# A change to a kernel

A Trainium2 kernel in Tile for eight cores. Each change is traced through the code before it is run; then its result is given, and at the end why.

## The inputs

From the reference program:

~~~python
kernel_name = 'mk_seq_preln_d2_jaxref_r8_d6b3ec'
~~~

The reference program's inputs, by name, type and shape, before any split over the cores:

~~~text
L0_attn_x: bfloat16 [2, 1024, 128]
L0_attn_Wq: bfloat16 [16, 64, 128]
L0_attn_bq: bfloat16 [16, 64]
L0_attn_Wk: bfloat16 [16, 64, 128]
L0_attn_bk: bfloat16 [16, 64]
L0_attn_Wv: bfloat16 [16, 64, 128]
L0_attn_bv: bfloat16 [16, 64]
L0_attn_proj: bfloat16 [1024, 128]
L0_ffn_W: bfloat16 [128, 128]
L0_ffn_Wp: bfloat16 [32, 128]
L0_ffn_bp: bfloat16 [32]
L0_ffn_sim: bfloat16 [32, 4]
L0_ffn_temp: bfloat16 [1]
L0_ffn_Wd0: bfloat16 [1, 128]
L0_ffn_Wu0: bfloat16 [128, 1]
L0_ffn_Wd1: bfloat16 [2, 128]
L0_ffn_Wu1: bfloat16 [128, 2]
L0_ffn_Wd2: bfloat16 [4, 128]
L0_ffn_Wu2: bfloat16 [128, 4]
L0_ffn_Wd3: bfloat16 [8, 128]
L0_ffn_Wu3: bfloat16 [128, 8]
L1_attn_W_k: bfloat16 [128, 128]
L1_attn_W_v: bfloat16 [128, 128]
L1_attn_W_o: bfloat16 [128, 128]
L1_ffn_Wr1: bfloat16 [128, 32]
L1_ffn_br1: bfloat16 [32]
L1_ffn_Wr2: bfloat16 [32, 8]
L1_ffn_br2: bfloat16 [8]
L1_ffn_Ws1: bfloat16 [128, 512]
L1_ffn_bs1: bfloat16 [512]
L1_ffn_Ws2: bfloat16 [512, 128]
L1_ffn_bs2: bfloat16 [128]
L1_ffn_We1: bfloat16 [8, 128, 512]
L1_ffn_be1: bfloat16 [8, 512]
L1_ffn_We2: bfloat16 [8, 512, 128]
L1_ffn_be2: bfloat16 [8, 128]
~~~

## The kernel

This version passes the check below. Parts that the changes do not touch are left out, as marked.

~~~python
import numpy as np
from contextlib import ExitStack
import concourse.bass as bass
from concourse import mybir
from concourse.masks import make_identity
F32 = mybir.dt.float32
BF16 = mybir.dt.bfloat16
F16 = mybir.dt.float16
ACTF = mybir.ActivationFunctionType
ALU = mybir.AluOpType
AX = mybir.AxisListType
EPS = 1e-5
GROUPS = [list(range(8))]
def input_shard_spec():
    heads = ("core_b", "hbm")
    return {
        "L0_attn_x": ("core_a", None, None),
        "L0_attn_Wq": (heads, None, None),
        "L0_attn_Wk": (heads, None, None),
        "L0_attn_Wv": (heads, None, None),
        "L0_attn_bq": (heads, None),
        "L0_attn_bv": (heads, None),
    }
class _Once:
    def __init__(self, pool):
        self.pool, self.tiles = pool, {}
    def tile(self, shape, dt, name):
        if name not in self.tiles:
            self.tiles[name] = self.pool.tile(shape, dt, name=name)
        return self.tiles[name]
def kernel(tc, ins, outs):
    with ExitStack() as ctx:
        _kernel(ctx, tc, ins, outs)
def _kernel(ctx, tc, ins, outs):
    nc = tc.nc
    out = outs[0]
    sb = _Once(ctx.enter_context(tc.tile_pool(name="sb", bufs=1)))
    psS = ctx.enter_context(tc.tile_pool(name="psS", bufs=2, space=bass.MemoryType.PSUM))
    psZ = ctx.enter_context(tc.tile_pool(name="psZ", bufs=1, space=bass.MemoryType.PSUM))
    psM = ctx.enter_context(tc.tile_pool(name="psM", bufs=2, space=bass.MemoryType.PSUM))
    pP = ctx.enter_context(tc.tile_pool(name="pP", bufs=6))
    nc.scalar.preload_act_table_set("natural_log_exp_and_others")
    def after(inst, earlier):
        tc.add_manual_dep(inst.ins, earlier.ins.name,
                          mybir.DependencyInfo(mybir.DependencyClass.NoSync, mybir.DependencyReason.DATA), reason="order")
    def sps(shape, dt=F32):
        return psS.tile(shape, dt, name="s_ps", tag="s")
    def mps(shape, dt=F32):
        return psM.tile(shape, dt, name="m_ps", tag="m")
    x = ins["L0_attn_x"]
    xb = sb.tile([128, 8, 128], BF16, name="xb")
# ... lines 52 to 54 left out
    pj = sb.tile([128, 16, 128], BF16, name="pj")
    wqkv = sb.tile([128, 3, 2, 128], BF16, name="wqkv")
    for i, nme in enumerate(("Wq", "Wk", "Wv")):
        nc.sync.dma_start(out=wqkv[:, i], in_=ins["L0_attn_" + nme][:, :, :].rearrange("(a two) d e -> (two d) a e", two=2))
    bqT = sb.tile([128, 2], BF16, name="bqT")
    with nc.allow_non_contiguous_dma(reason="small"):
        nc.sync.dma_start(out=bqT[:], in_=ins["L0_attn_bq"][:, :].rearrange("(a two) d -> (two d) a", two=2))
    bvT = sb.tile([128, 2], BF16, name="bvT")
# ... lines 63 to 65 left out
    wb1 = sb.tile([128, 128], BF16, name="wb1")
    nc.sync.dma_start(out=wb1[:], in_=ins["L0_ffn_W"][:, :])
    wb2 = sb.tile([64, 128], BF16, name="wb2")
    wu = sb.tile([128, 32], BF16, name="wu")
# ... lines 70 to 72 left out
    ident = sb.tile([128, 128], BF16, name="ident")
    make_identity(nc, ident[:])
    identh = sb.tile([128, 128], F16, name="identh")
# ... lines 76 to 80 left out
    sim = sb.tile([32, 4], BF16, name="sim")
    bp = sb.tile([32, 1], BF16, name="bp")
    temp = sb.tile([32, 1], BF16, name="temp")
    bpb = sb.tile([128, 32], BF16, name="bpb")
# ... lines 85 to 91 left out
    xo = sb.tile([128, 2, 128], BF16, name="xo")
    xov = x[0, bass.ds((pid_sp % 4) * 256, 256), :].rearrange("(h u) d -> h u d", h=4)
    for j in range(2):
        for a in range(2):
            nc.sync.dma_start(out=xo[64 * j + 32 * a:64 * j + 32 * a + 32, 0, :], in_=xov[2 * a + j, 0:32])
            for m in range(2):
                r0 = 64 * m + 32 * j + 16 * a
                nc.sync.dma_start(out=xo[r0:r0 + 16, 1, :], in_=xov[2 * a + j, 32 + 16 * m:48 + 16 * m])
    wc = sb.tile([128, 3, 128], BF16, name="wc")
    for i, nme in enumerate(("L1_attn_W_k", "L1_attn_W_v", "L1_attn_W_o")):
        nc.sync.dma_start(out=wc[:, i, :], in_=ins[nme][:, :])
    wkc = sb.tile([16, 128], BF16, name="wkc")
    nc.sync.dma_start(out=wkc[:], in_=ins["L1_attn_W_k"][bass.ds(pid_sp * 16, 16), :])
    w1 = sb.tile([128, 9, 512], BF16, name="w1")
    w1b = sb.tile([128, 9, 512], BF16, name="w1b")
    w2 = sb.tile([128, 9, 4, 128], BF16, name="w2")
# ... lines 108 to 111 left out
    wr1 = sb.tile([128, 32], BF16, name="wr1")
    wr1b = sb.tile([128, 32], BF16, name="wr1b")
    nc.sync.dma_start(out=wr1[:], in_=ins["L1_ffn_Wr1"][:, :])
    nc.sync.dma_start(out=wr1b[:], in_=ins["L1_ffn_Wr1"][127, :].partition_broadcast(128))
    wr2 = sb.tile([33, 8], BF16, name="wr2")
    nc.sync.dma_start(out=wr2[0:32, :], in_=ins["L1_ffn_Wr2"][:, :])
    nc.sync.dma_start(out=wr2[32:33, :], in_=ins["L1_ffn_br2"][:].unsqueeze(0))
    b2 = sb.tile([9, 128], BF16, name="b2")
# ... lines 120 to 123 left out
    nmask = sb.tile([128, 128], BF16, name="nmask")
# ... lines 125 to 127 left out
    epsc = sb.tile([128, 1], F32, name="epsc")
    nc.vector.memset(epsc[:], EPS)
    V = sb.tile([128, 8, 4, 65], F16, name="V")
    nc.gpsimd.memset(V[:, :, :, 64:65], 1.0)
    bdm = sb.tile([128, 128], BF16, name="bdm")
# ... lines 133 to 138 left out
    ones32 = sb.tile([32, 32], F32, name="ones32")
    nc.gpsimd.memset(ones32[:], 1.0)
    KA = sb.tile([128, 32, 32], BF16, name="KA")
    QA = sb.tile([128, 32, 32], BF16, name="QA")
    KT = sb.tile([128, 1024], BF16, name="KT")
    QTz = [sb.tile([128, 1024], BF16, name=f"QTz{g}") for g in range(4)]
# ... lines 145 to 150 left out
    perm = sb.tile([128, 2, 256], F32, name="perm")
    nc.gpsimd.memset(perm[:], 0.0)
    permv = perm[:].rearrange("p k (a j u) -> p k j a u", a=2, j=2)
    for j in range(2):
        nc.gpsimd.tensor_copy(out=permv[:, 0, j, :, 0:32], in_=ident[:, 64 * j:64 * j + 64].rearrange("p (a u) -> p a u", a=2))
        for m in range(2):
            nc.gpsimd.tensor_copy(out=permv[:, 1, j, :, 32 + 16 * m:48 + 16 * m],
                                  in_=ident[:, 64 * m + 32 * j:64 * m + 32 * j + 32].rearrange("p (a u) -> p a u", a=2))
    def rstd_act(rs, var):
        nc.scalar.activation(rs, var, ACTF.Ln, bias=epsc[:])
        return nc.scalar.activation(rs, rs, ACTF.Exp, scale=-0.5)
    rs_exp = [None, None]
    xn = sb.tile([128, 8, 128], F16, name="xn")
    xnT = sb.tile([128, 1024], F16, name="xnT")
    A16 = sb.tile([128, 2, 2, 128], F16, name="A16")
    cb = sb.tile([128, 2, 2], F32, name="cb")
    wvT = sb.tile([128, 256], BF16, name="wvT")
    qT = [sb.tile([128, 1024], F16, name=f"qT{h}") for h in range(4)]
    x1 = [sb.tile([128, 128], F32, name=f"x1_{k}") for k in range(2)]
    zn = [sb.tile([128, 8, 2, 64], F16, name=f"zn{a}") for a in range(2)]
    bvf = sb.tile([128, 2], F32, name="bvf")
    nc.gpsimd.tensor_copy(out=bvf[:], in_=bvT[:])
    zs2 = [sb.tile([128, n], F16, name=f"zs{m}") for m, n in enumerate((1024, 512, 512))]
    dens = sb.tile([128, 4, 8], F32, name="dens")
    warm = sb.tile([128, 512], BF16, name="warm")
    nc.vector.memset(warm[:], 0.0)
    w_ps = psZ.tile([128, 512], F32, name="w_ps", tag="z1")
# ... lines 178 to 180 left out
    def a_ln(q):
        st = sb.tile([128, 4, 6], F32, name=f"stA{q}")
        mv = sb.tile([128, 4, 2], F32, name=f"mvA{q}")
        rs = sb.tile([128, 4], F32, name=f"rsA{q}")
        nm = sb.tile([128, 4], F32, name=f"nmA{q}")
# ... lines 186 to 201 left out
    def a_transpose(q):
        t_ps = mps([128, 512], F16)
        for k in range(4):
            nc.tensor.transpose(t_ps[:, 128 * k:128 * (k + 1)], xn[:, 4 * q + k, :], identh[:])
        if q == 0:
            xT0[0] = nc.vector.tensor_copy(out=xnT[:, 0:512], in_=t_ps[:])
        else:
            nc.scalar.copy(out=xnT[:, 512:1024], in_=t_ps[:])
# ... lines 210 to 223 left out
    def a_wv():
        wv_ps = mps([128, 256], BF16)
        for a in range(2):
            nc.tensor.transpose(wv_ps[:, 128 * a:128 * a + 128], wqkv[:, 2, a, :], ident[:])
        nc.vector.tensor_copy(out=wvT[:], in_=wv_ps[:])
    def make_q(h, o, act):
        q_ps = mps([128, 512])
        sl = slice(512 * o, 512 * o + 512)
        nc.tensor.matmul(q_ps[:], lhsT=A16[:, h % 2, h // 2, :], rhs=xnT[:, sl], start=True, stop=True)
        c = cb[:, h % 2, h // 2:h // 2 + 1]
        if act:
            nc.scalar.activation(qT[h][:, sl], q_ps[:], ACTF.Identity, bias=c)
        else:
            nc.vector.tensor_scalar(out=qT[h][:, sl], in0=q_ps[:], scalar1=c, scalar2=None, op0=ALU.add)
    def make_v(k2):
        v_ps = mps([128, 2, 256])
        for o in range(2):
            nc.tensor.matmul(v_ps[:, o, :], lhsT=xnT[:, 256 * k2 + 128 * o:256 * k2 + 128 * o + 128], rhs=wvT[:],
                             start=True, stop=True)
        dst = V[:, 2 * k2:2 * k2 + 2, :, 0:64]
        src = v_ps[:].rearrange("p o (h d) -> p o h d", h=4)
        if k2 % 2 == 0:
            nc.scalar.copy(out=dst, in_=src)
        else:
            nc.vector.tensor_copy(out=dst, in_=src)
    NB = [(0, 4), (4, 2), (6, 2)]
    CH = [(0, slice(0, 128)), (1, slice(0, 64)), (1, slice(64, 128))]
    PIECES = [[[(0, 0, 4, 0), (1, 1, 4, 512), (3, 3, 4, 896)], [(2, 2, 4, 0)]],
              [[(i, 4, 6, 256 * i) for i in range(4)], [(4, 4, 6, 0), (5, 5, 6, 256)]],
              [[(i, 6, 8, 256 * i) for i in range(4)], [(4, 6, 8, 0), (5, 6, 8, 256), (6, 6, 8, 512), (7, 7, 8, 768)]]]
    safe = [False]
    identf = sb.tile([128, 128], F32, name="identf")
    mxs = sb.tile([128, 32], F32, name="mxs")
    nmx = sb.tile([32, 128], F32, name="nmx")
# ... lines 258 to 269 left out
        t_ps = mps([32, 128])
        nc.tensor.matmul(t_ps[:], lhsT=mxs[:], rhs=identf[:], start=True, stop=True)
        nc.vector.tensor_scalar(out=nmx[:], in0=t_ps[:], scalar1=-1.0, scalar2=None, op0=ALU.mult)
    def scores(h, pieces):
        s_ps = sps([128, 1024])
        for i, lo, hi, o in pieces:
            nc.tensor.matmul(s_ps[:, o:o + 128 * (hi - lo)], lhsT=xnT[:, 128 * i:128 * i + 128],
                             rhs=qT[h][:, 128 * lo:128 * hi], start=True, stop=(i != lo), skip_group_check=True)
            if i == lo:
                nc.tensor.matmul(s_ps[:, o:o + 128], lhsT=ident[:], rhs=nmask[:], start=False, stop=True, skip_group_check=True)
            if safe[0]:
                for blk in range(lo, hi):
                    row = 8 * h + blk
                    nc.tensor.matmul(s_ps[:, o + 128 * (blk - lo):o + 128 * (blk - lo) + 128],
                                     lhsT=identf[0:32, row:row + 1].to_broadcast([32, 128]), rhs=nmx[:],
                                     start=False, stop=True, skip_group_check=True)
        used = max(o + 128 * (hi - lo) for _, lo, hi, o in pieces)
        p_sb = pP.tile([128, 1024], BF16, name="p_sb", tag="p")
        nc.scalar.activation(p_sb[:, 0:used], s_ps[:, 0:used], ACTF.Exp, scale=0.125)
        return p_sb
    def pv(m, h, part, p_sb, z):
        first = part == 0
        b0 = NB[m][0]
        for i, lo, hi, o in PIECES[m][part]:
            for sblk in range(hi - 1, lo - 1, -1):
                nc.tensor.matmul(z[:, sblk - b0, :], lhsT=p_sb[:, o + 128 * (sblk - lo):o + 128 * (sblk - lo) + 128],
                                 rhs=V[:, i, h, :], start=first, stop=False, skip_group_check=True)
                first = False
    def znorm(m, h, z):
        b0, nb = NB[m]
        d = dens[:, h, b0:b0 + nb]
        nc.vector.tensor_copy(out=d, in_=z[:, 0:nb, 64])
        rd = pP.tile([128, 4], F32, name="rd", tag="rd")
        nc.vector.reciprocal(out=rd[:, 0:nb], in_=d)
        nc.vector.tensor_tensor(out=zn[h // 2][:, b0:b0 + nb, h % 2, :], in0=z[:, 0:nb, 0:64],
                                in1=rd[:, 0:nb].unsqueeze(2).to_broadcast([128, nb, 64]), op=ALU.mult)
    def ztrans(m, a):
        b0, nb = NB[m]
        t_ps = mps([128, 512], F16)
        for k in range(nb):
            nc.tensor.transpose(t_ps[:, 128 * k:128 * k + 128], zn[a][:, b0 + k].rearrange("p j d -> p (j d)"), identh[:])
        w = 128 * nb
        nc.vector.tensor_scalar(out=zs2[m][:, w * a:w * a + w], in0=t_ps[:, 0:w], scalar1=bvf[:, a:a + 1], scalar2=None, op0=ALU.add)
    def proj(m):
        k, r = CH[m]
        n = (r.stop - r.start) // 2
        o2 = sps([128, 2, 512])
        o_ps = [o2[:, j, 0:128] for j in range(2)]
        rows = [slice(r.start + n * j, r.start + n * j + n) for j in range(2)]
        for j16 in range(16):
            for j in range(2):
                q = slice(64 * j, 64 * j + 64)
                nc.tensor.matmul(o_ps[j][rows[j], :], lhsT=zs2[m][q, j16::16], rhs=pj[q, j16, :],
                                 start=(j16 == 0), stop=(j16 == 15), tile_position=(64 * j, rows[j].start))
        for j in range(2):
            nc.vector.scalar_tensor_tensor(out=x1[k][rows[j], :], in0=o_ps[j][rows[j], :], scalar=0.125, in1=xo[rows[j], k, :],
                                           op0=ALU.mult, op1=ALU.add)
    RB = 196
    rhsB = sb.tile([128, RB], F16, name="rhsB")
    biasB = sb.tile([128, 36], F32, name="biasB")
    wuT = sb.tile([32, 128], BF16, name="wuT")
    wcT = sb.tile([128, 3, 128], BF16, name="wcT")
    G = sb.tile([128, 128], BF16, name="G")
    wkcT = sb.tile([128, 16], BF16, name="wkcT")
    def prep_weights():
        simf = sb.tile([32, 4], F32, name="simf")
        sq = sb.tile([32, 4], F32, name="simsq")
# ... lines 337 to 340 left out
        nrm = sb.tile([32, 4], F32, name="nrm")
# ... lines 342 to 344 left out
        sc = sb.tile([32, 1], F32, name="sc")
        nc.gpsimd.tensor_scalar(out=sc[:], in0=temp[:], scalar1=float(np.log(1.0 / 0.01)), scalar2=None, op0=ALU.min)
        nc.scalar.activation(sc[:], sc[:], ACTF.Exp)
        bp128 = sb.tile([32, 128], BF16, name="bp128")
        nc.gpsimd.tensor_copy(out=bp128[:], in_=bp[:].to_broadcast([32, 128]))
        simn = sb.tile([32, 4], F16, name="simn")
# ... lines 351 to 371 left out
    def prep_c():
        c_ps = mps([128, 400], BF16)
        for i in range(3):
            nc.tensor.transpose(c_ps[:, 128 * i:128 * i + 128], wc[:, i, :], ident[:])
        nc.tensor.transpose(c_ps[:, 384:400], wkc[:], ident[0:16, 0:16])
        nc.vector.tensor_copy(out=wcT[:].rearrange("p a b -> p (a b)"), in_=c_ps[:, 0:384])
        nc.vector.tensor_copy(out=wkcT[:], in_=c_ps[:, 384:400])
        yield
        g_ps = mps([128, 128])
        nc.tensor.matmul(g_ps[:], lhsT=wcT[:, 1, :], rhs=wcT[:, 0, :], start=True, stop=True)
        mg = sb.tile([128, 128], BF16, name="mg")
        nc.vector.scalar_tensor_tensor(out=mg[:], in0=g_ps[:], scalar=float(1.0 / np.sqrt(8.0)), in1=bdm[:],
                                       op0=ALU.mult, op1=ALU.mult)
        yield
        g2_ps = mps([128, 128])
        nc.tensor.matmul(g2_ps[:], lhsT=mg[:], rhs=wcT[:, 2, :], start=True, stop=True)
        nc.vector.tensor_copy(out=G[:], in_=g2_ps[:])
    def prep_ffn():
        subs = [nc.gpsimd.tensor_tensor(out=wr1[:], in0=wr1[:], in1=wr1b[:], op=ALU.subtract)]
        nc.sync.dma_start(out=wr1[127:128, :], in_=ins["L1_ffn_br1"][:].unsqueeze(0))
        for e in range(9):
            subs.append(nc.gpsimd.tensor_tensor(out=w1[:, e, :], in0=w1[:, e, :], in1=w1b[:, e, :], op=ALU.subtract))
        for sub in subs:
            tc.add_manual_dep(sub.ins, qa_copy[0].ins.name,
                              mybir.DependencyInfo(mybir.DependencyClass.NoSync, mybir.DependencyReason.DATA), reason="late")
        nc.sync.dma_start(out=w1[127:128, 0:8, :], in_=ins["L1_ffn_be1"][:, :].unsqueeze(0))
        nc.sync.dma_start(out=w1[127:128, 8, :], in_=ins["L1_ffn_bs1"][:].unsqueeze(0))
    x2 = sb.tile([128, 2, 128], F32, name="x2")
    x2nT = [sb.tile([128, 128 if m == 0 else 64], BF16, name=f"x2nT{m}") for m in range(3)]
    every = [sb.tile([128, 8, 128 if m == 0 else 64], BF16, name=f"every{m}") for m in range(3)]
    def lnorm(src, dst, r, tag):
        st = sb.tile([128, 6], F32, name=f"st_{tag}")
        mv = sb.tile([128, 2], F32, name=f"mv_{tag}")
        rs = sb.tile([128, 1], F32, name=f"rs_{tag}")
        nc.vector.bn_stats(out=st[r], in_=src)
        nc.vector.bn_aggr(out=mv[r], in_=st[r])
        nc.scalar.activation(rs[r], mv[r, 1:2], ACTF.Ln, bias=epsc[r])
        nc.scalar.activation(rs[r], rs[r], ACTF.Exp, scale=-0.5)
        nc.vector.tensor_scalar(out=dst, in0=src, scalar1=mv[r, 0:1], scalar2=rs[r], op0=ALU.subtract, op1=ALU.mult)
    def stage_b(m):
        k, r = CH[m]
        n = r.stop - r.start
        xk = x1[k]
        x1n = sb.tile([128, 128], F16, name=f"x1n{m}")
        lnorm(xk[r], x1n[r], r, f"b{m}")
        yield
        yield
        t_ps = mps([128, 128], F16)
        nc.tensor.transpose(t_ps[:, 0:n], x1n[r], identh[r, r])
        x1nT = sb.tile([128, 128], F16, name=f"x1nT{m}")
        nc.vector.tensor_copy(out=x1nT[:, 0:n], in_=t_ps[:, 0:n])
        yield
        b_ps = mps([128, RB])
        nc.tensor.matmul(b_ps[r], lhsT=x1nT[:, 0:n], rhs=rhsB[:], start=True, stop=True)
        pr = sb.tile([128, 36], F32, name=f"pr{m}")
        nc.vector.tensor_tensor(out=pr[r], in0=b_ps[r, 128:164], in1=biasB[r], op=ALU.add)
        psq = sb.tile([128, 32], F32, name=f"psq{m}")
        pn = sb.tile([128, 1], F32, name=f"pn{m}")
        nc.scalar.activation(psq[r], pr[r, 0:32], ACTF.Square, accum_out=pn[r])
        mx = sb.tile([128, 1], F32, name=f"mxb{m}")
        nc.vector.tensor_reduce(out=mx[r], in_=pr[r, 32:36], axis=AX.X, op=ALU.max)
        lg = sb.tile([128, 4], F32, name=f"lg{m}")
        nc.vector.tensor_scalar(out=lg[r], in0=pr[r, 32:36], scalar1=mx[r], scalar2=None, op0=ALU.subtract)
        gate = sb.tile([128, 4], F32, name=f"gate{m}")
        nc.vector.tensor_scalar(out=gate[r], in0=lg[r], scalar1=0.0, scalar2=None, op0=ALU.is_ge)
        hd = sb.tile([128, 32], BF16, name=f"hd{m}")
        nc.vector.tensor_tensor(out=hd[r].rearrange("p (g r) -> p g r", g=4),
                                in0=b_ps[r, 164:196].rearrange("p (g r) -> p g r", g=4),
                                in1=gate[r].unsqueeze(2).to_broadcast([n, 4, 8]), op=ALU.mult)
        nc.vector.tensor_scalar(out=pn[r], in0=pn[r], scalar1=1e-24, scalar2=None, op0=ALU.max)
        nc.scalar.activation(pn[r], pn[r], ACTF.Ln)
        nc.scalar.activation(pn[r], pn[r], ACTF.Exp, scale=-0.5)
        ex = sb.tile([128, 4], F32, name=f"ex{m}")
        se = sb.tile([128, 1], F32, name=f"se{m}")
        nc.scalar.activation(ex[r], lg[r], ACTF.Exp, scale=pn[r], accum_out=se[r])
        nc.vector.tensor_tensor(out=xk[r], in0=xk[r], in1=b_ps[r, 0:128], op=ALU.add)
        yield
        h_ps = mps([32, 128], BF16)
        hdT = sb.tile([32, 128], BF16, name=f"hdT{m}")
        nc.tensor.transpose(h_ps[:, 0:n], hd[r], ident[r, r])
        nc.vector.tensor_copy(out=hdT[:, 0:n], in_=h_ps[:, 0:n])
        yield
        l_ps = mps([128, 128])
        nc.tensor.matmul(l_ps[r], lhsT=hdT[:, 0:n], rhs=wuT[:], start=True, stop=True)
        nc.vector.reciprocal(out=se[r], in_=se[r])
        nc.vector.scalar_tensor_tensor(out=x2[r, k, :], in0=l_ps[r], scalar=se[r], in1=xk[r], op0=ALU.mult, op1=ALU.add)
        x2n = sb.tile([128, 128], BF16, name=f"x2n{m}")
        lnorm(x2[r, k, :], x2n[r], r, f"c{m}")
        yield
        yield
        t2_ps = mps([128, 128], BF16)
        nc.tensor.transpose(t2_ps[:, 0:n], x2n[r], ident[r, r])
        nc.vector.tensor_copy(out=x2nT[m][:], in_=t2_ps[:, 0:n])
        with tc.collective(replica_groups=GROUPS, shared_outs=[every[m][:]], sems=1) as cc:
            (recv,) = cc.sems
            inc = cc.remote_dma_broadcast_einops(every[m][:], x2nT[m][:], remote_sem=recv, repeat="R p f -> S p R f")
            cc.wait_inc(recv, inc, acquire=[every[m][:]])
        yield
    qa_copy = [None]
    def c_prep(m):
        b0, nb = NB[m]
        q_ps = mps([128, 4, 2, 16])
        for c in range(nb):
            for b in range(2):
                src = every[0][:, 4 * b + c, :] if m == 0 else every[m][:, 4 * b + 2 * c:4 * b + 2 * c + 2, :].rearrange("p r f -> p (r f)")
                nc.tensor.matmul(q_ps[:, c, b, :], lhsT=src, rhs=wkcT[:], start=True, stop=True)
        KAf = KA[:, 4 * b0:4 * (b0 + nb)]
        QAf = QA[:, 4 * b0:4 * (b0 + nb)]
        nc.vector.tensor_copy(out=KAf[:, :, 0:8], in_=q_ps[:, 0:nb].rearrange("p c b (h k) -> p (c b h) k", h=2))
        qa_copy[0] = nc.gpsimd.tensor_copy(out=QAf[:, :, 0:8], in_=KAf[:, :, 0:8])
        sqt = sb.tile([128, 16, 8], F32, name=f"sqt{m}")[:, 0:4 * nb]
        nc.vector.tensor_tensor(out=sqt, in0=KAf[:, :, 0:8], in1=KAf[:, :, 0:8], op=ALU.mult)
        ssq = sb.tile([128, 16], F32, name=f"ssq{m}")[:, 0:4 * nb]
        nc.vector.tensor_reduce(out=ssq, in_=sqt, axis=AX.X, op=ALU.add)
        nc.vector.tensor_scalar(out=KAf[:, :, 8], in0=ssq, scalar1=-0.5, scalar2=None, op0=ALU.mult)
        nc.vector.scalar_tensor_tensor(out=KAf[:, :, 9], in0=ssq, scalar=-0.5, in1=KAf[:, :, 8],
                                       op0=ALU.mult, op1=ALU.subtract)
        nc.vector.tensor_copy(out=QAf[:, :, 10:12], in_=KAf[:, :, 8:10])
        yield
        yield
        t_ps = sps([128, 2, 1024], BF16)
        for c in range(nb):
            nc.tensor.transpose(t_ps[:, 0, 128 * c:128 * c + 128], KAf[:, 4 * c:4 * c + 4].rearrange("p g k -> p (g k)"), ident[:])
            nc.tensor.transpose(t_ps[:, 1, 128 * c:128 * c + 128], QAf[:, 4 * c:4 * c + 4].rearrange("p g k -> p (g k)"), ident[:])
        w = 128 * nb
        sl = slice(128 * b0, 128 * b0 + w)
        nc.scalar.copy(out=KT[:, sl], in_=t_ps[:, 0, 0:w])
        for g in range(4):
            r = slice(32 * g, 32 * g + 32)
            if g < 3:
                nc.vector.tensor_copy(out=QTz[g][r, sl], in_=t_ps[r, 1, 0:w])
            else:
                nc.scalar.copy(out=QTz[g][r, sl], in_=t_ps[r, 1, 0:w])
        ready[m] = True
        yield
    csc = float(2.0 / np.sqrt(8.0))
    cx = [None, None]
    def c_exp(pieces):
        s_ps = sps([128, 1024])
        for g, i, lo, hi, o in pieces:
            nc.tensor.matmul(s_ps[:, o:o + 128 * (hi - lo)], lhsT=KT[:, 128 * i:128 * i + 128],
                             rhs=QTz[g][:, 128 * lo:128 * hi], start=True, stop=True)
        used = max(o + 128 * (hi - lo) for _, _, lo, hi, o in pieces)
        e = pP.tile([128, 1024], BF16, name="e_sb", tag="e", bufs=12)
        nc.scalar.activation(e[:, 0:used], s_ps[:, 0:used], ACTF.Exp, scale=csc)
        return e
    def pvmm(g, kblk, lo, hi, rhs, start=False):
        r = slice(32 * g, 32 * g + 32)
        t = cx[lo // 4]
        lo4 = lo % 4
        nc.tensor.matmul(t[r, 128 * lo4:128 * (lo4 + hi - lo)], lhsT=KA[:, 4 * kblk + g, :], rhs=rhs,
                         start=start, stop=False, skip_group_check=True, tile_position=(0, 32 * g))
    def transposes(e, cols, dst):
        t_ps = mps([128, 1024], BF16)
        for m, o in enumerate(cols):
            nc.tensor.transpose(t_ps[:, 128 * m:128 * m + 128], e[:, o:o + 128], ident[:])
        nc.vector.tensor_copy(out=dst, in_=t_ps[:, 0:128 * len(cols)])
    clock = [0]
    due = []
    sides = []
    def side_step():
        for gen in list(sides):
            try:
                next(gen)
            except StopIteration:
                sides.remove(gen)
    def tick():
        for item in [d for d in due if d[0] <= clock[0]]:
            due.remove(item)
            item[1]()
        side_step()
        clock[0] += 1
    def later(lag, fn):
        due.append((clock[0] + lag, fn))
        due.sort(key=lambda d: d[0])
    ready = [False] * 3
    def need(m):
        while not ready[m]:
            tick()
    def triangle4():
        need(0)
        es, ets = {}, {}
        for g in range(4):
            es[g] = c_exp([(g, 0, 0, 4, 0), (g, 1, 1, 4, 512), (g, 3, 3, 4, 896)])
            ets[g] = pP.tile([128, 1024], BF16, name="et_sb", tag="et", bufs=8)
            later(2, lambda g=g: transposes(es[g], [128, 256, 640, 384, 768], ets[g][:, 0:640]))
            tick()
        e2 = c_exp([(g, 2, 2, 4, 256 * g) for g in range(4)])
        et2 = pP.tile([128, 1024], BF16, name="et_sb", tag="et", bufs=8)
        later(2, lambda: transposes(e2, [128, 384, 640, 896], et2[:, 0:512]))
        def up():
            for i, lo, o in ((0, 0, 0), (1, 1, 512), (3, 3, 896)):
                for g in range(4):
                    pvmm(g, i, lo, 4, es[g][:, o:o + 128 * (4 - lo)], start=(i == 0))
            for g in range(4):
                pvmm(g, 2, 2, 4, e2[:, 256 * g:256 * g + 256])
        def low():
            for j, lo, hi, o in ((1, 0, 1, 0), (2, 0, 2, 128), (3, 0, 2, 384)):
                for g in range(4):
                    pvmm(g, j, lo, hi, ets[g][:, o:o + 128 * (hi - lo)])
            for g in range(4):
                pvmm(g, 3, 2, 3, et2[:, 128 * g:128 * g + 128])
        later(2, up)
        later(3, low)
        tick()
    def rect4(b0, first):
        need(b0 // 2 - 1)
        es, ets = {}, {}
        for g in range(4):
            es[g] = c_exp([(g, i, b0, b0 + 2, 256 * i) for i in range(4)])
            ets[g] = pP.tile([128, 1024], BF16, name="et_sb", tag="et", bufs=8)
            later(2, lambda g=g: transposes(es[g], [256 * i + 128 * j for j in range(2) for i in range(4)], ets[g][:]))
            if g < 3:
                tick()
        def up():
            for i in range(4):
                for g in range(4):
                    pvmm(g, i, b0, b0 + 2, es[g][:, 256 * i:256 * i + 256], start=(first and i == 0))
        def low():
            for j in range(2):
                for g in range(4):
                    pvmm(g, b0 + j, 0, 4, ets[g][:, 512 * j:512 * j + 512])
        later(2, up)
        later(3, low)
        tick()
    def rect2():
        es, ets = {}, {}
        for a in range(2):
            es[a] = c_exp([(2 * a + gg, 4 + i, 6, 8, 512 * gg + 256 * i) for gg in range(2) for i in range(2)])
            ets[a] = pP.tile([128, 1024], BF16, name="et_sb", tag="et", bufs=8)
            later(2, lambda a=a: transposes(es[a], [512 * gg + 256 * i + 128 * j for gg in range(2) for j in range(2) for i in range(2)],
                                            ets[a][:]))
            if a == 0:
                tick()
        def up():
            for i in range(2):
                for g in range(4):
                    pvmm(g, 4 + i, 6, 8, es[g // 2][:, 512 * (g % 2) + 256 * i:512 * (g % 2) + 256 * i + 256])
        def low():
            for j in range(2):
                for g in range(4):
                    o = 512 * (g % 2) + 256 * j
                    pvmm(g, 6 + j, 4, 6, ets[g // 2][:, o:o + 256])
        later(2, up)
        later(3, low)
        tick()
    def triangle2(b0):
        e1 = c_exp([(g, b0, b0, b0 + 2, 256 * g) for g in range(4)])
        et = pP.tile([128, 1024], BF16, name="et_sb", tag="et", bufs=8)
        later(2, lambda: transposes(e1, [128 + 256 * g for g in range(4)], et[:, 0:512]))
        tick()
        e2 = c_exp([(g, b0 + 1, b0 + 1, b0 + 2, 128 * g) for g in range(4)])
        def up():
            for g in range(4):
                pvmm(g, b0, b0, b0 + 2, e1[:, 256 * g:256 * g + 256])
            for g in range(4):
                pvmm(g, b0 + 1, b0 + 1, b0 + 2, e2[:, 128 * g:128 * g + 128])
            for g in range(4):
                pvmm(g, b0 + 1, b0, b0 + 1, et[:, 128 * g:128 * g + 128])
        later(2, up)
        tick()
    def chunk_gen(m):
        yield
        proj(m)
        yield from stage_b(m)
        for _ in range(3):
            yield
        yield from c_prep(m)
    def ztrans_gen(m, h):
        ztrans(m, h // 2)
        if h == 3:
            sides.append(chunk_gen(m))
        yield
    pend = []
    def flush():
        m, h, part, p_sb, z = pend.pop(0)
        pv(m, h, part, p_sb, z)
        if part == 1:
            znorm(m, h, z)
            if h % 2 == 1:
                sides.append(ztrans_gen(m, h))
    extra = {
# ... lines 654 to 659 left out
        (0, 3, 0): [lambda: make_v(2), lambda: make_q(1, 1, False)],
        (1, 0, 0): [lambda: make_q(2, 1, True)],
        (1, 0, 1): [lambda: make_q(3, 1, False)],
        (1, 2, 0): [lambda: make_v(3)],
        (1, 3, 0): [lambda: sides.append(prep_c())],
    }
    okt = sb.tile([128, 32], F32, name="okt")
    okm = sb.tile([128, 1], F32, name="okm")
    okc = sb.tile([128, 1], BF16, name="okc")
    ones1 = sb.tile([128, 1], BF16, name="ones1")
    nc.gpsimd.memset(ones1[:], 1.0)
    flag = sb.tile([1, 1], mybir.dt.int32, name="flag")
    def unsafe_check():
        if safe[0]:
            return
        dv = dens[:].rearrange("p h k -> p (h k)")
        nc.vector.tensor_scalar(out=okt[:], in0=dv, scalar1=1e-26, scalar2=None, op0=ALU.is_ge)
        nc.vector.scalar_tensor_tensor(out=okt[:], in0=dv, scalar=1e34, in1=okt[:], op0=ALU.is_le, op1=ALU.mult)
        nc.vector.tensor_reduce(out=okm[:], in_=okt[:], axis=AX.X, op=ALU.min)
    def make_flag():
        if safe[0]:
            return
        nc.vector.tensor_reduce(out=okc[:], in_=crecv_t[0][:, :, 32], axis=AX.X, op=ALU.min)
        f_ps = mps([1, 1])
        nc.tensor.matmul(f_ps[:], lhsT=okc[:], rhs=ones1[:], start=True, stop=True)
        nc.vector.tensor_scalar(out=flag[:], in0=f_ps[:], scalar1=127.5, scalar2=None, op0=ALU.is_lt)
    crecv_t = [None]
    def front():
        if safe[0]:
            row_max()
        else:
            a_ln(0)
            a_weights()
            a_wv()
            a_transpose(0)
            make_q(0, 0, True)
        for m in range(3):
            for h in range(4):
                z = psZ.tile([128, NB[m][1], 65], F32, name=f"z_ps{h % 2}", tag=f"z{h % 2}")
                for part in range(2):
                    p_sb = scores(h, PIECES[m][part])
                    if len(pend) >= 2:
                        flush()
                    pend.append((m, h, part, p_sb, z))
                    if not safe[0]:
                        for fn in extra.get((m, h, part), []):
                            fn()
                    tick()
        flush()
        tick()
        flush()
        unsafe_check()
        cx[0] = psZ.tile([128, 512], F32, name="cx0", tag="z0")
        cx[1] = psZ.tile([128, 512], F32, name="cx1", tag="z1")
        triangle4()
        rect4(4, True)
        triangle2(4)
        rect4(6, False)
        if not safe[0]:
            prep_ffn()
        rect2()
        triangle2(6)
        while due:
            tick()
    def back():
        csend = sb.tile([128, 8, 33], BF16, name="csend")
        crecv = sb.tile([128, 8, 33], BF16, name="crecv")
        csv = csend[:, :, 0:32].rearrange("p (b c) (f h k) -> p b c f h k", b=2, f=2, h=2)
        for f in range(2):
            ctxT = sb.tile([128, 512], BF16, name=f"ctxT{f}")
            if f == 0:
                nc.vector.tensor_copy(out=ctxT[:], in_=cx[f][:])
            else:
                last_copy = nc.scalar.copy(out=ctxT[:].rearrange("p (c h u) -> p h c u", h=2, c=4),
                                           in_=cx[f][:].rearrange("p (h c u) -> p h c u", h=2, c=4))
# ... lines 735 to 738 left out
            rden = sb.tile([128, 4, 4], F32, name=f"rden{f}")
# ... lines 740 to 748 left out
        x3 = sb.tile([128, 2, 128], F32, name="x3")
        x3nT = sb.tile([128, 256], BF16, name="x3nT")
        wgt = sb.tile([128, 2, 9], F32, name="wgt")
        y = sb.tile([128, 2, 128], F32, name="y")
        crc = sb.tile([128, 2, 8, 16], BF16, name="crc")
# ... lines 754 to 757 left out
        ctb = sb.tile([128, 256], BF16, name="ctb")
        nc.vector.tensor_copy(out=ctb[:], in_=ct_ps[:])
        ao_ps = mps([128, 2, 128])
        t_ps = mps([128, 256], BF16)
        x3n = sb.tile([128, 2, 128], BF16, name="x3n")
# ... lines 763 to 765 left out
        st = sb.tile([128, 2, 6], F32, name="st_d")
        mv = sb.tile([128, 2, 2], F32, name="mv_d")
        rs = sb.tile([128, 2], F32, name="rs_d")
# ... lines 769 to 778 left out
        for k in range(2):
            nc.tensor.transpose(t_ps[:, 128 * k:128 * (k + 1)], x3n[:, k, :], ident[:])
        tokv = x3nT[:].rearrange("p (a j u) -> p j a u", a=2, j=2)
        nc.vector.tensor_copy(out=tokv[:, :, :, 0:32], in_=t_ps[:, 0:128].rearrange("p (j a u) -> p j a u", j=2, a=2))
        for m in range(2):
            nc.vector.tensor_copy(out=tokv[:, :, :, 32 + 16 * m:48 + 16 * m],
                                  in_=t_ps[:, 128 + 64 * m:192 + 64 * m].rearrange("p (j a u) -> p j a u", j=2, a=2))
        def ffn_in(e):
            h_ps = sps([128, 4, 256])
            w1v = w1[:, e, :].rearrange("p (i k) -> p k i", k=4)
            for k in range(4):
                nc.tensor.matmul(h_ps[:, k, :], lhsT=w1v[:, k, :], rhs=x3nT[:], start=True, stop=True)
            hs = pP.tile([128, 4, 256], BF16, name="hs", tag="hs", bufs=4)
            nc.scalar.activation(hs[:], h_ps[:], ACTF.Silu)
            return hs
        def ffn_out(e, hs):
            if e % 4 < 2:
                ye_ps = psZ.tile([128, 2, 128], F32, name="ye_ps", tag=f"z{e % 2}")
            else:
                ye_ps = mps([128, 2, 128])
            for t in range(2):
                for k in range(4):
                    nc.tensor.matmul(ye_ps[:, t, :], lhsT=hs[:, k, t::2], rhs=w2[:, e, k, :],
                                     start=(k == 0), stop=(k == 3))
            for t in range(2):
                nc.vector.scalar_tensor_tensor(out=y[:, t, :], in0=ye_ps[:, t, :], scalar=wgt[:, t, e:e + 1],
                                               in1=y[:, t, :], op0=ALU.mult, op1=ALU.add)
        r_ps = mps([32, 256])
        nc.tensor.matmul(r_ps[:], lhsT=wr1[:], rhs=x3nT[:], start=True, stop=True)
        r1T = sb.tile([33, 256], BF16, name="r1T")
# ... lines 809 to 813 left out
        mx = sb.tile([128, 2], F32, name="mxd")
        nc.vector.tensor_reduce(out=mx[:], in_=g_ps[:], axis=AX.X, op=ALU.max)
        ge = sb.tile([128, 2, 8], F32, name="ge")
        nc.vector.tensor_tensor(out=ge[:], in0=g_ps[:], in1=mx[:].unsqueeze(2).to_broadcast([128, 2, 8]), op=ALU.subtract)
        th = sb.tile([128, 2, 8], F32, name="thd")
# ... lines 819 to 822 left out
        top = sb.tile([128, 2, 8], F32, name="top8")
        for k in range(2):
            nc.vector.max(out=top[:, k, :], in_=ge[:, k, :])
        sg = sb.tile([128, 2], F32, name="sgd")
        nc.vector.tensor_reduce(out=sg[:], in_=ge[:], axis=AX.X, op=ALU.add)
        nc.vector.reciprocal(out=sg[:], in_=sg[:])
        df = sb.tile([128, 2], F32, name="dfd")
        ww = sb.tile([128, 2, 2], F32, name="wwd")
# ... lines 831 to 835 left out
        for k in range(2):
            tmp = sb.tile([128, 8], F32, name=f"tmpw{k}")
# ... lines 838 to 842 left out
        wgb = sb.tile([128, 2, 9], BF16, name="wgb")
# ... lines 844 to 847 left out
        wgT = sb.tile([9, 2, 128], BF16, name="wgT")
# ... lines 849 to 863 left out
        yb = sb.tile([128, 2, 128], BF16, name="yb")
        nc.vector.tensor_copy(out=yb[:], in_=y[:])
        fin = sb.tile([128, 8, 2, 128], BF16, name="fin")
# ... lines 867 to 877 left out
    with tc.If(redo == 1, preferred_fallthrough_block=False):
        safe[0] = True
        ready[:] = [False] * 3
# ... lines 881 to 884 left out
~~~

## The check

Each version is built for the chip and then run in the instruction-level simulator with its race detector on. The run must end, and the outputs must be finite and agree with the reference within bounds. A version can fail by a data race, a semaphore race, a deadlock, NaN or inf, wrong values, a read of memory that it has not written, or a refusal by the build. The simulator fills memory that was never written with NaN and refuses most reads of bytes that still belong to an earlier tile. Tile gives a tile its slot at its first write; tiles of one tag take their slots in the order in which the code first writes them, while other ready work may be reordered; a deadlock over slots is found when the kernel is built.

## Change 1, to the kernel above

~~~diff
--- before.py
+++ after.py
@@ -93,10 +93,8 @@
     xov = x[0, bass.ds((pid_sp % 4) * 256, 256), :].rearrange("(h u) d -> h u d", h=4)
     for j in range(2):
         for a in range(2):
-            nc.sync.dma_start(out=xo[64 * j + 32 * a:64 * j + 32 * a + 32, 0, :], in_=xov[2 * a + j, 0:32])
-            for m in range(2):
-                r0 = 64 * m + 32 * j + 16 * a
-                nc.sync.dma_start(out=xo[r0:r0 + 16, 1, :], in_=xov[2 * a + j, 32 + 16 * m:48 + 16 * m])
+            nc.sync.dma_start(out=xo[64 * j + 32 * a:64 * j + 32 * a + 32, :, :],
+                              in_=xov[2 * a + j].rearrange("(k u) d -> u k d", k=2))
     wc = sb.tile([128, 3, 128], BF16, name="wc")
     for i, nme in enumerate(("L1_attn_W_k", "L1_attn_W_v", "L1_attn_W_o")):
         nc.sync.dma_start(out=wc[:, i, :], in_=ins[nme][:, :])
@@ -152,10 +150,9 @@
     nc.gpsimd.memset(perm[:], 0.0)
     permv = perm[:].rearrange("p k (a j u) -> p k j a u", a=2, j=2)
     for j in range(2):
-        nc.gpsimd.tensor_copy(out=permv[:, 0, j, :, 0:32], in_=ident[:, 64 * j:64 * j + 64].rearrange("p (a u) -> p a u", a=2))
-        for m in range(2):
-            nc.gpsimd.tensor_copy(out=permv[:, 1, j, :, 32 + 16 * m:48 + 16 * m],
-                                  in_=ident[:, 64 * m + 32 * j:64 * m + 32 * j + 32].rearrange("p (a u) -> p a u", a=2))
+        for k in range(2):
+            nc.gpsimd.tensor_copy(out=permv[:, k, j, :, 32 * k:32 * k + 32],
+                                  in_=ident[:, 64 * j:64 * j + 64].rearrange("p (a u) -> p a u", a=2))
     def rstd_act(rs, var):
         nc.scalar.activation(rs, var, ACTF.Ln, bias=epsc[:])
         return nc.scalar.activation(rs, rs, ACTF.Exp, scale=-0.5)
@@ -170,7 +167,7 @@
     zn = [sb.tile([128, 8, 2, 64], F16, name=f"zn{a}") for a in range(2)]
     bvf = sb.tile([128, 2], F32, name="bvf")
     nc.gpsimd.tensor_copy(out=bvf[:], in_=bvT[:])
-    zs2 = [sb.tile([128, n], F16, name=f"zs{m}") for m, n in enumerate((1024, 512, 512))]
+    zs2 = [sb.tile([128, n], F16, name=f"zs{m}") for m, n in enumerate((1024, 1024))]
     dens = sb.tile([128, 4, 8], F32, name="dens")
     warm = sb.tile([128, 512], BF16, name="warm")
     nc.vector.memset(warm[:], 0.0)
@@ -246,11 +243,11 @@
             nc.scalar.copy(out=dst, in_=src)
         else:
             nc.vector.tensor_copy(out=dst, in_=src)
-    NB = [(0, 4), (4, 2), (6, 2)]
-    CH = [(0, slice(0, 128)), (1, slice(0, 64)), (1, slice(64, 128))]
+    NB = [(0, 4), (4, 4)]
+    CH = [(0, slice(0, 128)), (1, slice(0, 128))]
     PIECES = [[[(0, 0, 4, 0), (1, 1, 4, 512), (3, 3, 4, 896)], [(2, 2, 4, 0)]],
-              [[(i, 4, 6, 256 * i) for i in range(4)], [(4, 4, 6, 0), (5, 5, 6, 256)]],
-              [[(i, 6, 8, 256 * i) for i in range(4)], [(4, 6, 8, 0), (5, 6, 8, 256), (6, 6, 8, 512), (7, 7, 8, 768)]]]
+              [[(0, 4, 8, 0), (1, 4, 8, 512)], [(2, 4, 8, 0), (3, 4, 8, 512)],
+               [(4, 4, 8, 0), (5, 5, 8, 512), (7, 7, 8, 896)], [(6, 6, 8, 0)]]]
     safe = [False]
     identf = sb.tile([128, 128], F32, name="identf")
     mxs = sb.tile([128, 32], F32, name="mxs")
@@ -397,8 +394,8 @@
         nc.sync.dma_start(out=w1[127:128, 0:8, :], in_=ins["L1_ffn_be1"][:, :].unsqueeze(0))
         nc.sync.dma_start(out=w1[127:128, 8, :], in_=ins["L1_ffn_bs1"][:].unsqueeze(0))
     x2 = sb.tile([128, 2, 128], F32, name="x2")
-    x2nT = [sb.tile([128, 128 if m == 0 else 64], BF16, name=f"x2nT{m}") for m in range(3)]
-    every = [sb.tile([128, 8, 128 if m == 0 else 64], BF16, name=f"every{m}") for m in range(3)]
+    x2nT = [sb.tile([128, 128], BF16, name=f"x2nT{m}") for m in range(2)]
+    every = [sb.tile([128, 8, 128], BF16, name=f"every{m}") for m in range(2)]
     def lnorm(src, dst, r, tag):
         st = sb.tile([128, 6], F32, name=f"st_{tag}")
         mv = sb.tile([128, 2], F32, name=f"mv_{tag}")
@@ -408,6 +405,8 @@
         nc.scalar.activation(rs[r], mv[r, 1:2], ACTF.Ln, bias=epsc[r])
         nc.scalar.activation(rs[r], rs[r], ACTF.Exp, scale=-0.5)
         nc.vector.tensor_scalar(out=dst, in0=src, scalar1=mv[r, 0:1], scalar2=rs[r], op0=ALU.subtract, op1=ALU.mult)
+    def bps(m, shape, dt=F32):
+        return mps(shape, dt) if m == 0 else psZ.tile(shape, dt, name="b_ps", tag="z1")
     def stage_b(m):
         k, r = CH[m]
         n = r.stop - r.start
@@ -416,12 +415,12 @@
         lnorm(xk[r], x1n[r], r, f"b{m}")
         yield
         yield
-        t_ps = mps([128, 128], F16)
+        t_ps = bps(m, [128, 128], F16)
         nc.tensor.transpose(t_ps[:, 0:n], x1n[r], identh[r, r])
         x1nT = sb.tile([128, 128], F16, name=f"x1nT{m}")
         nc.vector.tensor_copy(out=x1nT[:, 0:n], in_=t_ps[:, 0:n])
         yield
-        b_ps = mps([128, RB])
+        b_ps = bps(m, [128, RB])
         nc.tensor.matmul(b_ps[r], lhsT=x1nT[:, 0:n], rhs=rhsB[:], start=True, stop=True)
         pr = sb.tile([128, 36], F32, name=f"pr{m}")
         nc.vector.tensor_tensor(out=pr[r], in0=b_ps[r, 128:164], in1=biasB[r], op=ALU.add)
@@ -446,12 +445,12 @@
         nc.scalar.activation(ex[r], lg[r], ACTF.Exp, scale=pn[r], accum_out=se[r])
         nc.vector.tensor_tensor(out=xk[r], in0=xk[r], in1=b_ps[r, 0:128], op=ALU.add)
         yield
-        h_ps = mps([32, 128], BF16)
+        h_ps = bps(m, [32, 128], BF16)
         hdT = sb.tile([32, 128], BF16, name=f"hdT{m}")
         nc.tensor.transpose(h_ps[:, 0:n], hd[r], ident[r, r])
         nc.vector.tensor_copy(out=hdT[:, 0:n], in_=h_ps[:, 0:n])
         yield
-        l_ps = mps([128, 128])
+        l_ps = bps(m, [128, 128])
         nc.tensor.matmul(l_ps[r], lhsT=hdT[:, 0:n], rhs=wuT[:], start=True, stop=True)
         nc.vector.reciprocal(out=se[r], in_=se[r])
         nc.vector.scalar_tensor_tensor(out=x2[r, k, :], in0=l_ps[r], scalar=se[r], in1=xk[r], op0=ALU.mult, op1=ALU.add)
@@ -459,7 +458,7 @@
         lnorm(x2[r, k, :], x2n[r], r, f"c{m}")
         yield
         yield
-        t2_ps = mps([128, 128], BF16)
+        t2_ps = bps(m, [128, 128], BF16)
         nc.tensor.transpose(t2_ps[:, 0:n], x2n[r], ident[r, r])
         nc.vector.tensor_copy(out=x2nT[m][:], in_=t2_ps[:, 0:n])
         with tc.collective(replica_groups=GROUPS, shared_outs=[every[m][:]], sems=1) as cc:
@@ -473,8 +472,7 @@
         q_ps = mps([128, 4, 2, 16])
         for c in range(nb):
             for b in range(2):
-                src = every[0][:, 4 * b + c, :] if m == 0 else every[m][:, 4 * b + 2 * c:4 * b + 2 * c + 2, :].rearrange("p r f -> p (r f)")
-                nc.tensor.matmul(q_ps[:, c, b, :], lhsT=src, rhs=wkcT[:], start=True, stop=True)
+                nc.tensor.matmul(q_ps[:, c, b, :], lhsT=every[m][:, 4 * b + c, :], rhs=wkcT[:], start=True, stop=True)
         KAf = KA[:, 4 * b0:4 * (b0 + nb)]
         QAf = QA[:, 4 * b0:4 * (b0 + nb)]
         nc.vector.tensor_copy(out=KAf[:, :, 0:8], in_=q_ps[:, 0:nb].rearrange("p c b (h k) -> p (c b h) k", h=2))
@@ -544,96 +542,61 @@
     def later(lag, fn):
         due.append((clock[0] + lag, fn))
         due.sort(key=lambda d: d[0])
-    ready = [False] * 3
+    ready = [False] * 2
     def need(m):
         while not ready[m]:
             tick()
-    def triangle4():
-        need(0)
+    def triangle4(b0):
+        need(b0 // 4)
         es, ets = {}, {}
         for g in range(4):
-            es[g] = c_exp([(g, 0, 0, 4, 0), (g, 1, 1, 4, 512), (g, 3, 3, 4, 896)])
+            es[g] = c_exp([(g, b0, b0, b0 + 4, 0), (g, b0 + 1, b0 + 1, b0 + 4, 512), (g, b0 + 3, b0 + 3, b0 + 4, 896)])
             ets[g] = pP.tile([128, 1024], BF16, name="et_sb", tag="et", bufs=8)
             later(2, lambda g=g: transposes(es[g], [128, 256, 640, 384, 768], ets[g][:, 0:640]))
             tick()
-        e2 = c_exp([(g, 2, 2, 4, 256 * g) for g in range(4)])
+        e2 = c_exp([(g, b0 + 2, b0 + 2, b0 + 4, 256 * g) for g in range(4)])
         et2 = pP.tile([128, 1024], BF16, name="et_sb", tag="et", bufs=8)
         later(2, lambda: transposes(e2, [128, 384, 640, 896], et2[:, 0:512]))
         def up():
-            for i, lo, o in ((0, 0, 0), (1, 1, 512), (3, 3, 896)):
+            for i, o in ((0, 0), (1, 512), (3, 896)):
                 for g in range(4):
-                    pvmm(g, i, lo, 4, es[g][:, o:o + 128 * (4 - lo)], start=(i == 0))
+                    pvmm(g, b0 + i, b0 + i, b0 + 4, es[g][:, o:o + 128 * (4 - i)], start=(b0 == 0 and i == 0))
             for g in range(4):
-                pvmm(g, 2, 2, 4, e2[:, 256 * g:256 * g + 256])
+                pvmm(g, b0 + 2, b0 + 2, b0 + 4, e2[:, 256 * g:256 * g + 256])
         def low():
-            for j, lo, hi, o in ((1, 0, 1, 0), (2, 0, 2, 128), (3, 0, 2, 384)):
+            for j, hi, o in ((1, 1, 0), (2, 2, 128), (3, 2, 384)):
                 for g in range(4):
-                    pvmm(g, j, lo, hi, ets[g][:, o:o + 128 * (hi - lo)])
+                    pvmm(g, b0 + j, b0, b0 + hi, ets[g][:, o:o + 128 * hi])
             for g in range(4):
-                pvmm(g, 3, 2, 3, et2[:, 128 * g:128 * g + 128])
+                pvmm(g, b0 + 3, b0 + 2, b0 + 3, et2[:, 128 * g:128 * g + 128])
         later(2, up)
         later(3, low)
         tick()
-    def rect4(b0, first):
-        need(b0 // 2 - 1)
+    def rect4(i0, first):
+        need(1)
         es, ets = {}, {}
         for g in range(4):
-            es[g] = c_exp([(g, i, b0, b0 + 2, 256 * i) for i in range(4)])
+            es[g] = c_exp([(g, i0 + i, 4, 8, 512 * i) for i in range(2)])
             ets[g] = pP.tile([128, 1024], BF16, name="et_sb", tag="et", bufs=8)
-            later(2, lambda g=g: transposes(es[g], [256 * i + 128 * j for j in range(2) for i in range(4)], ets[g][:]))
+            later(2, lambda g=g: transposes(es[g], [512 * i + 128 * j for j in range(4) for i in range(2)], ets[g][:]))
             if g < 3:
-                tick()
-        def up():
-            for i in range(4):
-                for g in range(4):
-                    pvmm(g, i, b0, b0 + 2, es[g][:, 256 * i:256 * i + 256], start=(first and i == 0))
-        def low():
-            for j in range(2):
-                for g in range(4):
-                    pvmm(g, b0 + j, 0, 4, ets[g][:, 512 * j:512 * j + 512])
-        later(2, up)
-        later(3, low)
-        tick()
-    def rect2():
-        es, ets = {}, {}
-        for a in range(2):
-            es[a] = c_exp([(2 * a + gg, 4 + i, 6, 8, 512 * gg + 256 * i) for gg in range(2) for i in range(2)])
-            ets[a] = pP.tile([128, 1024], BF16, name="et_sb", tag="et", bufs=8)
-            later(2, lambda a=a: transposes(es[a], [512 * gg + 256 * i + 128 * j for gg in range(2) for j in range(2) for i in range(2)],
-                                            ets[a][:]))
-            if a == 0:
                 tick()
         def up():
             for i in range(2):
                 for g in range(4):
-                    pvmm(g, 4 + i, 6, 8, es[g // 2][:, 512 * (g % 2) + 256 * i:512 * (g % 2) + 256 * i + 256])
+                    pvmm(g, i0 + i, 4, 8, es[g][:, 512 * i:512 * i + 512], start=(first and i == 0))
         def low():
-            for j in range(2):
+            for j in range(4):
                 for g in range(4):
-                    o = 512 * (g % 2) + 256 * j
-                    pvmm(g, 6 + j, 4, 6, ets[g // 2][:, o:o + 256])
+                    pvmm(g, 4 + j, i0, i0 + 2, ets[g][:, 256 * j:256 * j + 256])
         later(2, up)
         later(3, low)
         tick()
-    def triangle2(b0):
-        e1 = c_exp([(g, b0, b0, b0 + 2, 256 * g) for g in range(4)])
-        et = pP.tile([128, 1024], BF16, name="et_sb", tag="et", bufs=8)
-        later(2, lambda: transposes(e1, [128 + 256 * g for g in range(4)], et[:, 0:512]))
-        tick()
-        e2 = c_exp([(g, b0 + 1, b0 + 1, b0 + 2, 128 * g) for g in range(4)])
-        def up():
-            for g in range(4):
-                pvmm(g, b0, b0, b0 + 2, e1[:, 256 * g:256 * g + 256])
-            for g in range(4):
-                pvmm(g, b0 + 1, b0 + 1, b0 + 2, e2[:, 128 * g:128 * g + 128])
-            for g in range(4):
-                pvmm(g, b0 + 1, b0, b0 + 1, et[:, 128 * g:128 * g + 128])
-        later(2, up)
-        tick()
     def chunk_gen(m):
         yield
         proj(m)
         yield from stage_b(m)
+        sent[m] = True
         for _ in range(3):
             yield
         yield from c_prep(m)
@@ -643,10 +606,11 @@
             sides.append(chunk_gen(m))
         yield
     pend = []
+    sent = [False] * 2
     def flush():
         m, h, part, p_sb, z = pend.pop(0)
         pv(m, h, part, p_sb, z)
-        if part == 1:
+        if part == len(PIECES[m]) - 1:
             znorm(m, h, z)
             if h % 2 == 1:
                 sides.append(ztrans_gen(m, h))
@@ -693,10 +657,10 @@
             a_wv()
             a_transpose(0)
             make_q(0, 0, True)
-        for m in range(3):
+        for m in range(2):
             for h in range(4):
                 z = psZ.tile([128, NB[m][1], 65], F32, name=f"z_ps{h % 2}", tag=f"z{h % 2}")
-                for part in range(2):
+                for part in range(len(PIECES[m])):
                     p_sb = scores(h, PIECES[m][part])
                     if len(pend) >= 2:
                         flush()
@@ -709,16 +673,16 @@
         tick()
         flush()
         unsafe_check()
+        while not sent[1]:
+            side_step()
         cx[0] = psZ.tile([128, 512], F32, name="cx0", tag="z0")
         cx[1] = psZ.tile([128, 512], F32, name="cx1", tag="z1")
-        triangle4()
-        rect4(4, True)
-        triangle2(4)
-        rect4(6, False)
+        triangle4(0)
+        rect4(0, True)
+        rect4(2, False)
         if not safe[0]:
             prep_ffn()
-        rect2()
-        triangle2(6)
+        triangle4(4)
         while due:
             tick()
     def back():
@@ -730,8 +694,7 @@
             if f == 0:
                 nc.vector.tensor_copy(out=ctxT[:], in_=cx[f][:])
             else:
-                last_copy = nc.scalar.copy(out=ctxT[:].rearrange("p (c h u) -> p h c u", h=2, c=4),
-                                           in_=cx[f][:].rearrange("p (h c u) -> p h c u", h=2, c=4))
+                nc.scalar.copy(out=ctxT[:], in_=cx[f][:])
             cn_ps = mps([128, 4, 128], BF16)
             for c in range(4):
                 nc.tensor.transpose(cn_ps[:, c, :], ctxT[:, 128 * c:128 * c + 128], ident[:])
@@ -779,10 +742,9 @@
         for k in range(2):
             nc.tensor.transpose(t_ps[:, 128 * k:128 * (k + 1)], x3n[:, k, :], ident[:])
         tokv = x3nT[:].rearrange("p (a j u) -> p j a u", a=2, j=2)
-        nc.vector.tensor_copy(out=tokv[:, :, :, 0:32], in_=t_ps[:, 0:128].rearrange("p (j a u) -> p j a u", j=2, a=2))
-        for m in range(2):
-            nc.vector.tensor_copy(out=tokv[:, :, :, 32 + 16 * m:48 + 16 * m],
-                                  in_=t_ps[:, 128 + 64 * m:192 + 64 * m].rearrange("p (j a u) -> p j a u", j=2, a=2))
+        for k in range(2):
+            nc.vector.tensor_copy(out=tokv[:, :, :, 32 * k:32 * k + 32],
+                                  in_=t_ps[:, 128 * k:128 * k + 128].rearrange("p (j a u) -> p j a u", j=2, a=2))
         def ffn_in(e):
             h_ps = sps([128, 4, 256])
             w1v = w1[:, e, :].rearrange("p (i k) -> p k i", k=4)
@@ -877,7 +839,8 @@
     redo = nc.values_load(flag[0:1, 0:1], min_val=0, max_val=1)
     with tc.If(redo == 1, preferred_fallthrough_block=False):
         safe[0] = True
-        ready[:] = [False] * 3
+        ready[:] = [False] * 2
+        sent[:] = [False] * 2
         nc.scalar.preload_act_table_set("natural_log_exp_and_others")
         front()
         back()
~~~

### Trace

1. Hunks in diff order.
- `xo`: nine-odd small loads become four loads of `[32, 2, 128]`.
- `perm`: the k=1 columns change from 16-wide pieces to 32-wide ones.
- `zs2`: two tiles of 1024 columns replace 1024/512/512.
- `NB`, `CH`, `PIECES`: two chunks of four blocks; chunk 1 has four parts.
- `x2nT`, `every`: two of each, 128 wide.
- `bps`: chunk 1's stage_b PSUM tiles move from psM tag "m" to psZ tag "z1".
- `c_prep`: one source form, `every[m][:, 4 * b + c, :]`.
- `ready`, `triangle4(b0)`, `rect4(i0, first)`: rewritten; `rect2` and `triangle2` removed.
- `sent`: set in `chunk_gen`, awaited in `front`.
- `flush` and `front` loops: two chunks, `len(PIECES[m])` parts.
- `back`: plain copy of `cx[1]`, name `last_copy` gone; `tokv` copies in 32-wide pieces.
- The redo branch resets `ready` and `sent`.

2. Row layout. `proj(1)` has n = 64, rows 0:64 and 64:128, and `lhsT=zs2[1][q, j16::16]` gives 1024/16 = 64 columns. Column 512a + 128k + t lands at row 32a + 8k + t//16, so partition 64j + 32a + u is head 2a+j, row 32 + u. Is `xo` in that order? It is loaded from `xov[2 * a + j]` with `(k u) d -> u k d`, so k=1 holds rows 32..63. `perm` sends ident columns 64j+32a+u to (a, j, 32k+u), and `tokv` does the same. The three agree.

3. Block layout. Block 4+c of chunk 1 is now core 4b+c's 128 rows. Before, blocks 4..7 were (half, core, u), and the `cx[1]` copy reordered them. The plain copy fits the new order. Whether an unseen line still names `last_copy` cannot be told from the printed lines.

4. PSUM space. psS takes 2 × 4 KiB = 4 banks, psM 2, psZ z0 and z1 2: 8 of 8, as before. A z tile is 4 × 65 × 4 = 1040 B, inside one 2 KiB bank.

5. Can "z1" form a slot cycle? In `front`, the tiles of z1 in code order end with z of (1,3), then the five `b_ps` of `stage_b(1)`, then `cx1`. `chunk_gen(1)` is appended only by `ztrans_gen(1, 3)`, appended in `flush` after `znorm(1, 3, z)`, the last reader of z. Each of the five tiles is read out before the next is written: `b_ps` ends at `in1=b_ps[r, 0:128]`, ahead of `h_ps`. `while not sent[1]: side_step()` advances the generator past `yield from stage_b(m)` before `cx[1]` is first written. No cycle.

6. Does that while loop end at build? After the last flush `sides` holds `ztrans_gen(1, 3)`; its first step appends `chunk_gen(1)`, which needs about ten more steps and sets `sent[1]`. It ends.

7. Layer-1 tags. `triangle4(0)` writes e tiles at clocks 0..4, counted from its start, and its `low` is due at 7. `rect4(0, True)` gets its first et tile written at clock 7, sorted after that `low` by stable order. At most 5 et tiles are live then, against 8 buffers; e tiles stay below 12. Indices: rect transposes put (j, i) at 256j + 128i, and `low` reads `256 * j:256 * j + 256` for targets i0, i0+1. Correct. Start flags: `b0 == 0 and i == 0` opens `cx[0]` over 512 columns, `first and i == 0` opens `cx[1]`, one per quadrant. The Trainium skill (PSUM page) keeps the zero region to the bank and the quadrants written, so the four groups g do not clear each other.

8. Attention scores, chunk 1. Part 0 is (0,4,8,0) and (1,4,8,512): two banks. Part 2 is 512 + 384 + 128 = 1024 columns; piece (7,7,8,896) starts in the bank of piece 5, but piece 5's mask matmul has been issued already, so its bits are no longer needed. In `pv(1, ...)` the first matmul with `start=True` is sblk 7 of block 0, and the remaining three sblks find clear bits and overwrite. Correct.

9. Operands of `pv`: `rhs=V[:, i, h, :]`. Who writes V for i = 4..7, and when? `make_v(k2)` writes `V[:, 2 * k2:2 * k2 + 2, :, 0:64]`, so blocks 6 and 7 come from `make_v(3)`. The unchanged table has `(1, 2, 0): [lambda: make_v(3)]`. `make_v(2)` for blocks 4, 5 is at `(0, 3, 0)`, early enough. Before the change blocks 6 and 7 were first used by chunk 2, after all of chunk 1. Now they are in chunk 1, parts 2 and 3.

10. The loop by hand, m = 1, with `if len(pend) >= 2: flush()`:
- (1,0,0): flush (0,3,0).
- (1,0,1): flush (0,3,1).
- (1,0,2): flush (1,0,0), blocks 0, 1.
- (1,0,3): flush (1,0,1), blocks 2, 3.
- (1,1,0): flush (1,0,2), pieces 4, 5 and (7,7,8,896): reads `V[:, 7, 0, :]`.
- (1,1,1): flush (1,0,3), piece 6: reads `V[:, 6, 0, :]`.
- (1,1,2), (1,1,3): flush (1,1,0), (1,1,1).
- (1,2,0): flush (1,1,2), reads `V[:, 7, 1, :]`, and only afterwards the extra runs `make_v(3)`.
The read at (1,1,0) precedes the only printed writer of block 7 by four iterations.

11. Might Tile's dependency tracking put the write first? It keeps traced order: the read comes first and the later write becomes a write after read. Might another write cover the bytes? `nc.gpsimd.memset(V[:, :, :, 64:65], 1.0)` covers only column 64, and V comes once from the bufs=1 pool. Columns 0:64 of blocks 6 and 7 are unwritten, hence NaN in the simulator.

12. Where does the NaN go? The matmul for sblk 7 mixes NaN into z[:, 3, 0:64]; column 64 stays finite because the memset covers it, so `dens` is finite and `unsafe_check` is not tripped by it. `znorm` puts NaN in `zn`, then `ztrans`, `proj(1)` and `x1[1]`.

13. Other timing moved by longer chunk 1. q columns 512:1024 for heads 2 and 3 are made at (1,0,0) and (1,0,1), before (1,2,0). Those of heads 0 and 1: head 1 at (0,3,0); head 0 is in lines left out, but the old chunk 1 needed it at the same place. `prep_c` is appended at (1,3,0), the twelfth iteration after (1,0,0), and its first step writes `wkcT`. `c_prep(0)` is reached at the fourteenth, so `wkcT` is ready.

14. Weighing. Layouts, banks, slots and loops of the rewrite hold. The unmoved `make_v(3)` is a fault on every schedule: heads 0 and 1 read V blocks 6 and 7 before they are written. Nothing found stops the build first. The read is not of another tile's bytes but of NaN-filled memory, so the forecast is that NaN shows on the way, in z or `zn`; a report naming the unwritten read is the nearest alternative.

Verdict before the run: it produces NaN or inf (chance of passing: 4 in 100).

### Result

The version read memory that it had not written, or went out of bounds.

~~~text
concourse.bass_interp.WorkerFailure: Worker process crashed during simulation: 1 (exit code 1), 2 (exit code 1), 3 (exit code 1), 4 (exit code 1), 5 (exit code 1), 6 (exit code 1), 7 (exit code 1), 8 (exit code 1)
Worker 1 raised RuntimeError: Attempt to read data for sbuf tensor V_193 (id: 32) accessed memory that's partially uninitialized
(The other workers' errors are in this exception's `raised`, and on stderr.)
~~~

## Trying a fix

Step 10 found this fault: the partly uninitialized V_193 is the tile V, whose blocks 6 and 7 are read before `make_v(3)` runs at `(1, 2, 0)`. The writer must be traced before the flush in (1, 1, 0); moving its key keeps both the new chunks and V's layout.

~~~diff
--- before.py
+++ after.py
@@ -625,5 +625,5 @@
         (1, 0, 0): [lambda: make_q(2, 1, True)],
         (1, 0, 1): [lambda: make_q(3, 1, False)],
-        (1, 2, 0): [lambda: make_v(3)],
+        (1, 0, 2): [lambda: make_v(3)],
         (1, 3, 0): [lambda: sides.append(prep_c())],
     }
~~~

At (1, 0, 2) `make_v(3)` follows the flush of part 0, which reads only blocks 0 and 1, and precedes the reads of blocks 6 and 7. `make_v(2)` already used the same half of `xnT`. The extra "m" tile is written and read out at once, so no slot cycle arises. What remains is a second fault behind this one, in the chunk-1 layout, in left-out lines or in the "z1" tiles; the traced layouts and counts speak against it. Chance of passing: 84 in 100.

The patched version passed the check.

The run confirms that writing V blocks 6 and 7 at `(1, 0, 2)` cures the fault, and that the forecast second fault did not show; it was simulated, not run on a chip. No part of the merge is given up. The key stands one iteration earlier than needed: `(1, 0, 3)` would also precede the flush at (1, 1, 0), though no run tested it. The other hunks passed only together.

## Why change 1 failed

An operand must be written earlier in traced order, because Tile orders a later write after an earlier read. The code shows the order, and the message names V as partly unwritten. In the first kernel `NB` kept these blocks for chunk 2, whose flushes all follow (1, 2, 0). A chip would be harmed too (not run): the matmul would use whatever those SBUF bytes held, and `dens`, built from column 64, would not reveal it.

The trace in hindsight. The cause was reached, but the expected symptom was not: step 14's forecast "that NaN shows on the way" is false, as the simulator stopped at the read. Steps 9 and 10 decided the case.

Step 1: "nine-odd small loads" is false; 2 × 2 × (1 + 2) = 12 loads.

Step 14: "heads 0 and 1 read V blocks 6 and 7 before they are written" is false for one pair. (1,1,3) is flushed at (1,2,1), after `make_v(3)`, so head 1 reads only block 7 early; head 0 reads both early.

Step 3 left `last_copy` open on unseen lines, and step 13 left head 0's second q half there. The patched version passes with the left-out lines as they are, which settles both.

To carry over. When loop chunks are merged under a deferred-flush pipeline, list the first flush that reads each block and check that the entry in the side-work table that writes that block comes before it. A finite check built only from the memset ones column does not cover the data columns.
